# A change to a kernel

A Trainium2 kernel in raw Bass. Each change is traced through the code before it is run; then its result is given, and at the end why.

## The kernel

This version passes the check below. Parts that the changes do not touch are left out, as marked.

~~~python
from contextlib import ExitStack
import concourse.bass as bass
from concourse import mybir
FP32 = mybir.dt.float32
INT32 = mybir.dt.int32
ALU = mybir.AluOpType
ACT = mybir.ActivationFunctionType
AX = mybir.AxisListType
P = 128
TILES = 8
SLOTS = 5
RING = 3
WIN = 72
FAR = 2.0 ** 50
NEG = -1e30
SLOPE = 0.2
EPS = 1e-5
CB = 4
def gnn(nc, x, src, dst, edge_attr, w0, att_src, att_dst, bias0, w_pre, b_pre, w1, b1, w2, b2, out):
    N, D = x.shape
    E = src.shape[0]
    GE = P * TILES
    GROUPS = -(-E // GE)
    ROUNDS = (GROUPS - 1) // SLOTS
    LAST = GROUPS - 1
    LAST_E = E - LAST * GE
    LAST_T = next(t for t in range(1, TILES + 1) if LAST_E % t == 0 and LAST_E // t <= P)
# ... lines 28 to 30 left out
    CN = CB * P
    CHUNKS = -(-N // CN)
    LAST_N = N - (CHUNKS - 1) * CN
    assert LAST_N <= P and CHUNKS % RING == 1
    FULL = N // P
    NP = CHUNKS * CN
    assert NP >= N + WIN
    TG = GROUPS // 2
    assert GROUPS == 2 * TG and TG <= P
    DUE = 16
    assert CHUNKS <= DUE
    MAXW = -(-(N - 1) // WIN)
    BITS = N.bit_length()
    ctx = ExitStack()
    with ctx:
        def sb(name, shape, dt=FP32):
            return ctx.enter_context(nc.sbuf_tensor(name, shape, dt))
        def sem(name):
            return ctx.enter_context(nc.semaphore(name))
        def sems(name, n):
            return [sem(f"{name}{i}") for i in range(n)]
        table0 = nc.dram_tensor("table0", (N, D2), FP32, kind="Internal").ap()
        table1 = nc.dram_tensor("table1", (N, D), FP32, kind="Internal").ap()
        iota = sb("iota", [P, NP], mybir.dt.int16)
# ... lines 55 to 57 left out
        x1 = sb("x1", [P, NP // P, D])
# ... lines 59 to 62 left out
        onehot = sb("onehot", [P, SLOTS, TILES * WIN])
# ... lines 64 to 76 left out
        ident = sb("ident", [P, P])
# ... lines 78 to 91 left out
        xs = sb("xs", [P, RING, CB * D])
# ... lines 93 to 95 left out
        rowt = sb("rowt", [P, RING, CB * D2])
# ... lines 97 to 106 left out
        low = sb("low", [TG, 2])
# ... lines 108 to 113 left out
        run = sb("run", [1, GROUPS])
        win_tab = sb("win_tab", [1, 3, GROUPS], INT32)
        group_no = sb("group_no", [TG, 2], INT32)
        chunk_end = sb("chunk_end", [TG, CHUNKS - 1], INT32)
        begun = sb("begun", [TG, CHUNKS - 1, 2])
        begun_col = sb("begun_col", [2 * (CHUNKS - 1), 1])
        since = sb("since", [1, CHUNKS - 1])
        ready = onehot[0:1, :, :].rearrange("p s n -> p (s n)")[:, 0:ROUNDS * (CHUNKS - 1)]\
            .rearrange("p (r c) -> p r c", c=CHUNKS - 1)
        ready_n = sb("ready_n", [1, ROUNDS + 2])
        due_tab = sb("due_tab", [1, ROUNDS + 1], INT32)
        bank = [ctx.enter_context(nc.psum_tensor(f"bank{i}", [P, 512], FP32)) for i in range(8)]
# ... lines 126 to 142 left out
        s_v = sem("s_v")
# ... lines 144 to 165 left out
        m_kc = sem("m_kc")
# ... lines 167 to 169 left out
        m_st = sem("m_st")
# ... lines 171 to 181 left out
        f_st = sem("f_st")
        f_v = sem("f_v")
        class Edge:
            def __init__(self, n):
                self.src = sems(f"e{n}_src", SLOTS)
                self.dst = sems(f"e{n}_dst", SLOTS)
                self.attr = sems(f"e{n}_attr", SLOTS)
                self.rows = sems(f"e{n}_rows", SLOTS)
                self.go = sem(f"e{n}_go")
                self.free = sem(f"e{n}_free")
                self.pad = sem(f"e{n}_pad")
                self.acc = sem(f"e{n}_acc")
                self.v = sem(f"e{n}_v")
        class Top:
            def __init__(self, n):
                self.top = sem(f"{n}_top")
                self.topt = sem(f"{n}_topt")
                self.away = sem(f"{n}_away")
                self.diag = sem(f"{n}_diag")
                self.topb = sem(f"{n}_topb")
                self.score = sem(f"{n}_score")
                self.w = sem(f"{n}_w")
        e0, e1 = Edge(0), Edge(1)
        t0, tx = Top("t0"), Top("tx")
# ... lines 206 to 211 left out
        p_acc0, px_acc0 = bank[2][0:D1, 0:WIN], bank[5][0:D1, 0:WIN]
        p_node, p_node2 = bank[6], bank[7]
        p_line = bank[7][0:1, 0:2 * GROUPS]
        p_begun = bank[7][0:2 * (CHUNKS - 1), 2 * GROUPS:2 * GROUPS + TG]
        p_since = bank[7][0:1, 0:2 * (CHUNKS - 1)]
        p_acc1, px_acc1 = [bank[i][0:D, 0:WIN] for i in range(SLOTS)], bank[5][0:D, 0:WIN]
        assert SLOTS <= 5
        def by_tile(t):
            return t.rearrange("p (j n) -> p j n", j=TILES)
        def rows0(u):
            return rows[:, u, :].rearrange("p (j d) -> p j d", j=TILES)
        def rows1(u):
            return rows[:, u, 0:TILES * D].rearrange("p (j d) -> p j d", j=TILES)
        def over_tiles(t):
            return t[:, None, :].broadcast_to([P, TILES, WIN])
        def over_window(t):
            return t[:, :, None].broadcast_to([P, TILES, WIN])
        def by_block(t, w=D):
            return t[:, 0:CB * w].rearrange("p (b d) -> p b d", d=w)
        def columns(c):
            return bass.ds(c * CN, CN)
        def groups(eng, body, after_round=None):
            with eng.Fori(0, ROUNDS) as it:
                for u in range(SLOTS):
                    body(it * SLOTS + u, it, u)
                if after_round:
                    after_round(it)
            return body(LAST, ROUNDS, 0)
        due_regs = {}
        def due(eng, k, body):
            packed = eng.value_load(due_tab[0:1, bass.ds(k, 1)], min_val=0, max_val=CHUNKS * DUE)
            with eng.If((packed & (DUE - 1)) > 0):
                if eng not in due_regs:
                    due_regs[eng] = eng.alloc_register("due"), eng.alloc_register("chunk")
                n_reg, chunk_reg = due_regs[eng]
                eng.reg_alu(n_reg, packed, DUE - 1, ALU.bitwise_and)
                eng.reg_alu(chunk_reg, packed, DUE.bit_length() - 1, ALU.logical_shift_right)
                with eng.Fori(0, eng.snap(n_reg, min_val=0, max_val=CHUNKS - 1)):
                    body(eng.snap(chunk_reg, min_val=0, max_val=CHUNKS - 2))
                    eng.reg_add(chunk_reg, chunk_reg, 1)
        def rest(eng, body):
            due(eng, ROUNDS, body)
            body(CHUNKS - 1, 1)
        def nodes(c, blocks):
            return bass.ds(c * CN, blocks * P)
        def chunks(eng, *stages, enter=None):
            most = max(lead for lead, _ in stages)
            rounds = (CHUNKS - most) // RING
            def peeled(t):
                for lead, body in stages:
                    c = t + lead
                    if 0 <= c < CHUNKS:
                        body(c, c % RING, c // RING)
            for t in range(-most, 0):
                peeled(t)
            if enter:
                enter()
            with eng.Fori(0, rounds) as it:
                for u in range(RING):
                    for lead, body in stages:
                        body(it * RING + (u + lead), (u + lead) % RING, it + (u + lead) // RING)
            for t in range(rounds * RING, CHUNKS):
                peeled(t)
        def gathered(g, it):
            return 16 * (TILES * it + (LAST_T if g is LAST else TILES))
        class Steps:
            def __init__(self, eng, s, base, most):
                self.eng, self.s, self.base, self.n, self.most = eng, s, base, 0, most
            def step(self, ins):
                self.n += 1
                assert self.n <= self.most
                ins.then_inc(self.s, 1)
            def wait(self, n=None):
                self.eng.wait_ge(self.s, self.base + (n or self.n))
            def link(self, ins):
                self.step(ins)
                self.wait()
            def done(self):
                assert self.n == self.most
        block = ctx.enter_context(nc.Block())
        @block.sync
        def _(sp):
            sp.dma_start(w0x[0:D, 0:D], w0).then_inc(s_w0, 16)
            sp.dma_start(att[:, 0:1], att_src.rearrange("(d a) -> d a", a=1)).then_inc(s_w0, 16)
            sp.dma_start(att[:, 1:2], att_dst.rearrange("(d a) -> d a", a=1)).then_inc(s_w0, 16)
            for i, (a, b) in enumerate(parts):
                sp.dma_start(x1[:, a * CB:b * CB, :], x[a * CN:b * CN, :].rearrange("(b p) d -> p b d", p=P))\
                    .then_inc(s_x[i], 16)
            sp.wait_ge(s_fill, 1)
            sp.dma_start(x1[0:LAST_N, (CHUNKS - 1) * CB, :], x[(CHUNKS - 1) * CN:N, :]).then_inc(s_x[-1], 16)
            for i, (a, b) in enumerate(parts):
                sp.wait_ge(s_x[i], 16)
                sp.sem_inc(a_in, b - a)
            sp.wait_ge(s_x[-1], 16)
            sp.sem_inc(a_in, 1)
            def store_table():
                with sp.Fori(0, CHUNKS // RING) as it:
                    for u in range(RING):
                        c = it * RING + u
                        sp.wait_ge(a_rowc, c + 1)
                        sp.dma_start(table0[bass.ds(c * CN, CN), :].rearrange("(b p) d -> p b d", p=P),
                                     by_block(rowt[:, u, :], D2)).then_inc(a_st[u], 16)
                sp.wait_ge(a_rowc, CHUNKS)
                sp.dma_start(table0[(CHUNKS - 1) * CN:N, :], rowt[0:LAST_N, 0, 0:D2]).then_inc(a_st[0], 16)
            def load_edges(e, attrs):
                def body(g, it, u):
                    n, t = (LAST_E, LAST_T) if g is LAST else (GE, TILES)
                    m = n // t
                    sp.wait_ge(e.free, g + 1)
                    sp.dma_start(src_i[0:m, u, 0:t], src[bass.ds(g * GE, n)].rearrange("(p j) -> p j", j=t))\
                        .then_inc(e.src[u], 16)
                    if g is LAST:
                        sp.dma_start(dst_i[:, u, :], no_node[:, :]).then_inc(e.pad, 16)
                        sp.wait_ge(e.pad, 16)
                    sp.dma_start(dst_i[0:m, u, 0:t], dst[bass.ds(g * GE, n)].rearrange("(p j) -> p j", j=t))\
                        .then_inc(e.dst[u], 16)
                    if attrs:
                        sp.dma_start(attr[0:m, u, 0:t * D],
                                     edge_attr[bass.ds(g * GE, n), :].rearrange("(p j) d -> p (j d)", j=t))\
                            .then_inc(e.attr[u], 16)
                return body
            store_table()
            groups(sp, load_edges(e0, False))
            sp.wait_ge(e0.free, GROUPS + SLOTS)
            groups(sp, load_edges(e1, True))
        @block.gpsimd
        def _(pool):
            pool.memset(ident[:, :], 0.0).then_inc(s_const, 1)
            pool.wait_ge(s_const, 1)
            pool.affine_select(out=ident[:, :], in_=ident[:, :], compare_op=ALU.not_equal, fill=1.0,
                               base=0, pattern=[[-1, P]], channel_multiplier=1).then_inc(s_const, 1)
            pool.iota(group_no[:, :], pattern=[[TG, 2]], base=1, channel_multiplier=1)
            pool.iota(chunk_end[:, :], pattern=[[CN, CHUNKS - 1]], base=CN, channel_multiplier=0)
            pool.iota(steps_i[:, :], pattern=[[WIN, MAXW]], base=WIN, channel_multiplier=0).then_inc(s_const, 1)
            pool.iota(iota[:, :], pattern=[[1, NP]], base=0, channel_multiplier=0).then_inc(s_const, 1)
            pool.wait_ge(s_const, 4)
            pool.memset(acc[D:D1, :], 1.0).then_inc(s_const, 1)
            def gather(e, table, width):
                def body(g, it, u):
                    pool.wait_ge(e.src[u], 16 * (it + 1))
                    pool.sem_inc(e.go, 1)
                    for j in range(LAST_T if g is LAST else TILES):
                        pool.indirect_dma_start(rows[:, u, j * width:(j + 1) * width], None, table,
                                                bass.IndirectOffsetOnAxis(ap=src_i[:, u, j:j + 1], axis=0))\
                            .then_inc(e.rows[u], 16)
                return body
            for u in range(RING):
                pool.wait_ge(a_st[u], 16 * (1 + CHUNKS // RING + (u == 0)))
            groups(pool, gather(e0, table0, D2))
            pool.wait_ge(m_st, 16 * (CHUNKS + 1))
            groups(pool, gather(e1, table1, D))
        @block.scalar
        def _(act):
            act.dma_start(dsts[:, 0, :], dst[0:TG * GE].rearrange("(p e) -> p e", e=GE)).then_inc(s_dsts, 16)
            act.dma_start(dsts[0:TG - 1, 1, :], dst[TG * GE:LAST * GE].rearrange("(p e) -> p e", e=GE))\
                .then_inc(s_dsts, 16)
# ... lines 368 to 372 left out
            act.dma_start(dsts[TG - 1:TG, 1, tail:GE].rearrange("p (a b) -> p a b", b=rep),
                          dst[E - rep:E].rearrange("(p a b) -> p a b", p=1, a=1)
                          .broadcast_to([1, (GE - tail) // rep, rep])).then_inc(s_dsts, 16)
            act.dma_start(w_prex[0:D, :], w_pre).then_inc(s_w, 16)
            act.dma_start(w_prex[D:D1, :], b_pre.rearrange("(a d) -> a d", a=1)).then_inc(s_w, 16)
# ... lines 378 to 383 left out
            def turned(c, u, r):
                act.wait_ge(a_t, c + 1)
                act.activation(colw[0:D, u, :], bank[u][0:D, :], ACT.Copy).then_inc(a_tc, 1)
            def columns0(c, u, r):
                act.wait_ge(a_h, c + 1)
                act.activation(acc[0:D, columns(c)], bank[6][0:D, :], ACT.Copy).then_inc(a_hc, 1)
                act.wait_ge(a_col, c + 1)
                act.activation(adst[:, columns(c)], bank[u][:, :], ACT.Copy)
                act.activation(zcol[:, u, :], bank[3 + u][:, :], ACT.Copy, scale=SLOPE).then_inc(a_colc, 1)
# ... lines 393 to 396 left out
            def away(g, it, u):
                first = act.value_load(win_tab[0:1, 0, bass.ds(g, 1)], min_val=0, max_val=(MAXW + 1) << BITS)
                act.reg_alu(act_lo, first, (1 << BITS) - 1, ALU.bitwise_and)
                lo = act.snap(act_lo, min_val=0, max_val=N - 1)
                act.wait_ge(e0.dst[u], 16 * (it + 1))
                act.activation(far_dst[:, u, :], dst_i[:, u, :], ACT.Copy, scale=-FAR).then_inc(e0_far, 1)
                act.wait_ge(e0_far, g + 1)
                for j in range(TILES):
                    last = act.activation(by_tile(onehot[:, u, :])[:, j, :], iota[:, bass.ds(lo, WIN)], ACT.Square,
                                          scale=FAR, bias=far_dst[:, u, j:j + 1])
                last.then_inc(t0.away, 1)
            act_lo = act.alloc_register("window")
            def weights(g, it, u):
                if g is not LAST:
                    away(g + 1, it + (u + 1) // SLOTS, (u + 1) % SLOTS)
                act.wait_ge(t0.score, g + 1)
                act.activation(fade[:, u, :], drop[:, :], ACT.Exp)
                act.activation(onehot[:, u, :], score[:, :], ACT.Exp).then_inc(t0.w, 1)
                further = act.value_load(win_tab[0:1, 1, bass.ds(g, 1)], min_val=0, max_val=MAXW)
                with act.If(further > 0):
# ... lines 417 to 419 left out
                        act.activation(fade_x[:, :], drop[:, :], ACT.Exp)
                        act.activation(onehot_x[:, :], score[:, :], ACT.Exp).then_inc(tx.w, 1)
            act.wait_ge(s_tab, 2)
            def middle(c, blocks=CB):
                act.wait_ge(m_rden, c + 1)
                for b in range(blocks):
                    last = act.activation(rowu[:, 0, b * D:(b + 1) * D], p_node[:, b * D1:b * D1 + D], ACT.Tanh,
                                          scale=rden[:, 0, b:b + 1])
                last.then_inc(m_th, 1)
                act.wait_ge(m_var, c + 1)
                act.activation(var[:, 1, 0:blocks], var[:, 0, 0:blocks], ACT.Sqrt).then_inc(m_dev, 1)
                act.wait_ge(m_x1t, c + 1)
                act.activation(colw[0:D, 0, 0:blocks * P], p_node2[0:D, 0:blocks * P], ACT.Copy).then_inc(m_colw, 1)
                act.wait_ge(m_h, c + 1)
                act.wait_ge(m_st, 16 * (c + 1))
                act.activation(rowt[:, 0, 0:blocks * D], p_node2[:, 0:blocks * D], ACT.Gelu).then_inc(m_g, 1)
                act.wait_ge(m_g, c + 1)
                store(table1, c, blocks).then_inc(m_st, 16)
                act.activation(x1[:, bass.ds(c * CB, blocks), :], by_block(xs[:, 0, :])[:, 0:blocks, :], ACT.Copy)\
                    .then_inc(m_kept, 1)
            def store(dram, c, blocks):
                if blocks == CB:
                    return act.dma_start(dram[bass.ds(c * CN, CN), :].rearrange("(b p) d -> p b d", p=P),
                                         by_block(rowt[:, 0, :]))
                return act.dma_start(dram[c * CN:N, :], rowt[0:LAST_N, 0, 0:D])
            act.sem_inc(t0.w, 1)
            act.sem_inc(m_st, 16)
            act.sem_inc(f_st, 16)
            away(0, 0, 0)
            groups(act, weights, lambda it: due(act, it, middle))
            rest(act, middle)
            def final(c, blocks=CB):
                act.wait_ge(f_y1, c + 1)
                act.activation(colw[0:D, 0, 0:blocks * P], p_node[0:D, 0:blocks * P], ACT.Gelu, bias=b1s[:, 0:1])\
                    .then_inc(f_g1, 1)
                act.wait_ge(f_y2, c + 1)
                act.activation(colv[0:D, 0, 0:blocks * P], p_node2[0:D, 0:blocks * P], ACT.Gelu, bias=b2s[:, 0:1])\
                    .then_inc(f_g2, 1)
                act.wait_ge(f_st, 16 * (c + 1))
                act.wait_ge(f_var, c + 1)
                act.activation(var[:, 1, 0:blocks], var[:, 0, 0:blocks], ACT.Sqrt).then_inc(f_dev, 1)
                act.wait_ge(f_o, c + 1)
                store(out, c, blocks).then_inc(f_st, 16)
            with act.Fori(0, ROUNDS) as it:
                due(act, it, final)
            rest(act, final)
            act.wait_ge(f_st, 16 * (CHUNKS + 1))
        @block.tensor
        def _(pe):
            pe.wait_ge(s_w0, 16 * 3)
            pe.wait_ge(s_const, 2)
            pe.wait_ge(s_fill, 2)
            pe.transpose(bank[7][0:D, 0:D], w0x[0:D, 0:D], ident[0:D, 0:D]).then_inc(s_prep, 1)
            pe.wait_ge(s_prepc, 1)
            pe.matmul(bank[7][0:D, 128:130], w0t[:, :], att[:, :], start=True, stop=True).then_inc(s_prep, 1)
            pe.wait_ge(s_prepc, 2)
            def turn(c, u, r):
                pe.wait_ge(a_x, c + 1)
                for b in range(CB):
                    last = pe.transpose(bank[u][0:D, b * P:(b + 1) * P], xs[:, u, b * D:(b + 1) * D], ident[:, :])
                last.then_inc(a_t, 1)
            def project(c, u, r):
                pe.wait_ge(a_tc, c + 1)
                for b in range(CB):
                    last = pe.matmul(bank[3 + u][:, b * D2:(b + 1) * D2], colw[:, u, b * P:(b + 1) * P], w0x[:, :],
                                     start=True, stop=True)
                last.then_inc(a_row, 1)
# ... lines 487 to 492 left out
            pe.transpose(p_begun, begun[:, :, :].rearrange("p c k -> p (c k)"), ident[0:TG, 0:TG])\
                .then_inc(s_line, 1)
            pe.wait_ge(s_begun, 1)
            pe.matmul(p_since, begun_col[:, :], ident[0:2 * (CHUNKS - 1), 0:2 * (CHUNKS - 1)], start=True, stop=True)\
                .then_inc(s_since, 1)
            def by_column(c, u, r):
                xt = peak[0:D, columns(c)]
                pe.wait_ge(a_peak, c + 1)
                pe.wait_ge(a_hc, c + 1)
                pe.matmul(bank[6][0:D, :], w0x[0:D, 0:D], xt, start=True, stop=True).then_inc(a_h, 1)
                pe.matmul(bank[u][:, :], w0dst[:, :], xt, start=True, stop=True)
                pe.matmul(bank[3 + u][:, :], w0both[:, :], xt, start=True, stop=True).then_inc(a_col, 1)
            pe.wait_ge(a_rowc, CHUNKS)
            pe.wait_ge(a_keep, CHUNKS)
            chunks(pe, (0, by_column))
            pe.wait_ge(a_peak, CHUNKS + RING)
            pe.matmul(p_acc0, zeros[:, 0:D1], zeros[:, 0:WIN], start=True, stop=True).then_inc(e0.acc, 1)
            pe.wait_ge(s_tab, 2)
            def spread_top(t, top_t, topb, n):
                pe.wait_ge(t.top, n)
                pe.transpose(top_t, top[:, :], ident[:, :]).then_inc(t.topt, 1)
                pe.wait_ge(t.diag, n)
                pe.matmul(topb, ones[0:WIN, :], top_diag[:, :], start=True, stop=True).then_inc(t.topb, 1)
            def window_sum(total, weights, u, tiles):
                for j in tiles:
                    last = pe.matmul(total, rows0(u)[:, j, 0:D1], by_tile(weights)[:, j, :],
                                     start=j == 0, stop=j == TILES - 1)
                return last
            def attend(g, it, u):
# ... lines 522 to 528 left out
                if g is not LAST and u == SLOTS - 1:
                    due(pe, it, middle)
                pe.wait_ge(t0.w, g + 2)
                pe.wait_ge(e0.free, g + SLOTS)
                window_sum(p_acc0, onehot[:, u, :], u, range(TILES // 2))
                if g is not LAST:
                    spread_top(t0, p_top, p_topb, g + 2)
                window_sum(p_acc0, onehot[:, u, :], u, range(TILES // 2, TILES)).then_inc(e0.acc, 1)
            def middle(c, blocks=CB):
                pe.wait_ge(m_col, c + 1)
                for b in range(blocks):
                    last = pe.matmul(p_node[:, b * D1:(b + 1) * D1], colv[:, 0, b * P:(b + 1) * P], turn_b[:, :],
                                     start=True, stop=True)
                last.then_inc(m_t, 1)
                pe.wait_ge(m_x1, c + 1)
                for b in range(blocks):
                    last = pe.transpose(p_node2[0:D, b * P:(b + 1) * P], xs[:, 0, b * D:(b + 1) * D], ident[:, :])
                last.then_inc(m_x1t, 1)
                pe.wait_ge(m_colw, c + 1)
                for b in range(blocks):
                    last = pe.matmul(p_node2[:, b * D:(b + 1) * D], colw[:, 0, b * P:(b + 1) * P], w_prex[:, :],
                                     start=True, stop=True)
                last.then_inc(m_h, 1)
# ... lines 552 to 555 left out
            rest(pe, middle)
            pe.matmul(p_acc1[SLOTS - 1], zeros[:, 0:D], zeros[:, 0:WIN], start=True, stop=True).then_inc(e1.acc, 1)
            def window1(total, hot, u, counted):
                for j in range(TILES):
                    last = pe.matmul(total, rows1(u)[:, j, :], by_tile(hot)[:, j, :],
                                     start=j == 0, stop=j == TILES - 1)
                last.then_inc(counted, 1)
            def gather_sum(g, it, u):
                pe.wait_ge(e1_hot, g + 1)
                pe.wait_ge(e1_msg, g + 1)
                window1(p_acc1[u], onehot[:, u, :], u, e1.acc)
                further = pe.value_load(win_tab[0:1, 1, bass.ds(g, 1)], min_val=0, max_val=MAXW)
                with pe.If(further > 0):
                    before = pe.value_load(win_tab[0:1, 2, bass.ds(g, 1)], min_val=0, max_val=GROUPS * MAXW)
                    with pe.Fori(0, further) as k:
                        pe.wait_ge(x1_hot, before + k + 1)
                        window1(px_acc1, onehot_x[:, :], u, x1_acc)
            def final(c, blocks=CB):
                pe.wait_ge(f_go, c + 1)
                pe.matmul(p_node[0:D, 0:blocks * P], w1s[:, :], acc[0:D, nodes(c, blocks)], start=True, stop=True)\
                    .then_inc(f_y1, 1)
                pe.wait_ge(f_g1, c + 1)
                pe.matmul(p_node2[0:D, 0:blocks * P], w2s[:, :], colw[0:D, 0, 0:blocks * P], start=True, stop=True)\
                    .then_inc(f_y2, 1)
                pe.wait_ge(f_s, c + 1)
                for b in range(blocks):
                    last = pe.transpose(p_node[:, b * D:(b + 1) * D], colv[0:D, 0, b * P:(b + 1) * P],
                                        ident[0:D, 0:D])
                last.then_inc(f_t, 1)
# ... lines 585 to 587 left out
        def _(v):
# ... lines 589 to 614 left out
            def stage(c, u, r):
                v.wait_ge(a_in, c + 1)
                v.tensor_copy(by_block(xs[:, u, :]), x1[:, bass.ds(c * CB, CB), :]).then_inc(a_x, 1)
            def keep_turned(c, u, r):
                v.wait_ge(a_tc, c + 1)
                v.tensor_copy(peak[0:D, columns(c)], colw[0:D, u, :]).then_inc(a_keep, 1)
            def copy_out(c, u, r):
                v.wait_ge(a_row, c + 1)
                v.wait_ge(a_st[u], 16 * (r + 1))
                v.tensor_copy(rowt[:, u, :], bank[3 + u][:, 0:CB * D2]).then_inc(a_rowc, 1)
            def spans():
                v.wait_ge(s_dsts, 64)
                v.wait_ge(s_const, 3)
                v.tensor_reduce(low[:, :], dsts[:, :, :], AX.X, ALU.min)
                v.tensor_reduce(high[:, :], dsts[:, :, :], AX.X, ALU.max).then_inc(s_v, 1)
                v.wait_ge(s_v, 3)
                v.tensor_tensor(high[:, :], high[:, :], low[:, :], ALU.subtract).then_inc(s_v, 1)
                v.wait_ge(s_v, 4)
                v.tensor_tensor(more[:, :, :], high[:, :, None].broadcast_to([TG, 2, MAXW]),
                                steps_i[:, None, :].broadcast_to([TG, 2, MAXW]), ALU.is_ge).then_inc(s_v, 1)
                v.tensor_tensor(begun[:, :, :], low[:, None, :].broadcast_to([TG, CHUNKS - 1, 2]),
                                chunk_end[:, :, None].broadcast_to([TG, CHUNKS - 1, 2]), ALU.is_lt).then_inc(s_v, 1)
                v.wait_ge(s_v, 6)
                v.tensor_tensor(begun[:, :, :], begun[:, :, :], group_no[:, None, :].broadcast_to([TG, CHUNKS - 1, 2]),
                                ALU.mult)
                v.tensor_reduce(extra[:, :], more[:, :, :], AX.X, ALU.add).then_inc(s_tab0, 1)
            chunks(v, (0, keep_turned), (0, copy_out), (3, stage), enter=spans)
            v.sem_inc(a_peak, RING)
# ... lines 643 to 647 left out
            v.scalar_tensor_tensor(win_tab[:, 0, :], line[:, 1, :], float(1 << BITS), line[:, 0, :], ALU.mult, ALU.add)
            v.tensor_tensor_scan(upto[:, :], run[:, :], line[:, 1, :], 0.0, ALU.mult, ALU.add).then_inc(s_v, 1)
            v.wait_ge(s_v, 7)
            v.tensor_tensor(win_tab[:, 2, :], upto[:, :], line[:, 1, :], ALU.subtract).then_inc(s_tab, 1)
            v.wait_ge(s_since, 1)
            v.wait_ge(s_const, 5)
            v.tensor_reduce(since[:, :], p_since.rearrange("p (c k) -> p c k", k=2), AX.X, ALU.max).then_inc(s_v, 1)
            v.wait_ge(s_v, 8)
            v.tensor_tensor(ready[:, :, :], since[:, None, :].broadcast_to([1, ROUNDS, CHUNKS - 1]),
                            iota[0:1, SLOTS - 1:GROUPS - 1:SLOTS][:, :, None].broadcast_to([1, ROUNDS, CHUNKS - 1]),
                            ALU.is_le).then_inc(s_v, 1)
            v.memset(ready_n[:, 0:1], 0.0)
            v.memset(ready_n[:, ROUNDS + 1:ROUNDS + 2], CHUNKS - 1.0)
            v.wait_ge(s_v, 9)
            v.tensor_reduce(ready_n[:, 1:ROUNDS + 1], ready[:, :, :], AX.X, ALU.add).then_inc(s_v, 1)
            v.wait_ge(s_v, 10)
            v.scalar_tensor_tensor(due_tab[:, :], ready_n[:, 0:ROUNDS + 1], DUE - 1.0, ready_n[:, 1:ROUNDS + 2],
                                   ALU.mult, ALU.add).then_inc(s_tab, 1)
            v.wait_ge(s_tab, 2)
            def peaks(c, u, r):
                v.wait_ge(a_colc, c + 1)
                v.tensor_tensor(peak[:, columns(c)], bank[3 + u][:, :], zcol[:, u, :], ALU.max).then_inc(a_peak, 1)
            chunks(v, (0, peaks))
            v.wait_ge(a_peak, CHUNKS + RING)
# ... lines 672 to 674 left out
            def load_window(g):
                return v.value_load(win_tab[0:1, 0, bass.ds(g, 1)], min_val=0, max_val=(MAXW + 1) << BITS)
            windows = {}
            def set_window(before, now, u):
                if u == 0:
                    v.reg_mov(prev_reg, before)
                    v.reg_mov(now_reg, now)
                else:
                    windows["before"], windows["now"] = before, now
            def window(u, name):
                if u == 0:
                    windows["before"] = v.snap(prev_reg, min_val=0, max_val=N - 1)
                    windows["now"] = v.snap(now_reg, min_val=0, max_val=(MAXW + 1) << BITS)
                now = windows["now"]
                lo_reg, further_reg = v.alloc_register(f"lo_{name}"), v.alloc_register(f"further_{name}")
                v.reg_alu(lo_reg, now, (1 << BITS) - 1, ALU.bitwise_and)
                v.reg_alu(further_reg, now, BITS, ALU.logical_shift_right)
                lo = v.snap(lo_reg, True, min_val=0, max_val=N - 1)
                further = v.snap(further_reg, True, min_val=0, max_val=MAXW)
                return lo, further, windows["before"]
            def scores(st, lo, u):
                st.link(v.tensor_tensor(by_tile(other[:, :]), over_window(dst_i[:, u, :]),
                                        over_tiles(iota[:, bass.ds(lo, WIN)]), ALU.not_equal))
                st.link(v.scalar_tensor_tensor(by_tile(other[:, :]), by_tile(other[:, :]), NEG,
                                               over_window(rows0(u)[:, :, D1]), ALU.mult, ALU.add))
            def largest(t):
                v.tensor_reduce(top[:, :], other[:, :].rearrange("p (j n) -> p n j", j=TILES), AX.X, ALU.max)\
                    .then_inc(t.top, 1)
            def shift(st, lo):
                st.step(v.tensor_tensor(by_tile(score[:, :]), by_tile(other[:, :]),
                                        over_tiles(adst[:, bass.ds(lo, WIN)]), ALU.add))
# ... lines 706 to 724 left out
            STEPSX = 11
# ... lines 726 to 761 left out
            def normed(st, y, blocks, made, rooted, n, to, given):
                for b in range(blocks):
                    last = v.bn_stats(bst[:, b, :], y[:, b, :])
                st.link(last)
                v.sem_inc(s_mark, 1)
                for b in range(blocks):
                    last = v.bn_aggr(mv[:, 0, 2 * b:2 * b + 2], bst[:, b, :])
                st.link(last)
                here = slice(0, blocks)
                v.tensor_scalar(var[:, 0, here], mv[:, 0, :].rearrange("p (b k) -> p b k", k=2)[:, here, 1], EPS, None,
                                ALU.add).then_inc(made, 1)
                v.wait_ge(rooted, n)
                st.link(v.reciprocal(rstd[:, 0, here], var[:, 1, here]))
                st.link(v.scalar_tensor_tensor(newton[:, here], var[:, 0, here], -0.5, rstd[:, 0, here],
                                               ALU.mult, ALU.mult))
                st.link(v.tensor_tensor(newton[:, here], newton[:, here], rstd[:, 0, here], ALU.mult))
                st.link(v.scalar_tensor_tensor(rstd[:, 0, here], newton[:, here], 1.5, rstd[:, 0, here],
                                               ALU.add, ALU.mult))
                for b in range(blocks):
                    last = v.tensor_scalar(to[:, b, :], y[:, b, :], mv[:, 0, 2 * b:2 * b + 1], rstd[:, 0, b:b + 1],
                                           ALU.subtract, ALU.mult)
                last.then_inc(given, 1)
            def middle(c, blocks=CB):
                st = Steps(v, m_v, c * 8, 8)
                v.tensor_copy(colv[:, 0, 0:blocks * P], acc[:, nodes(c, blocks)]).then_inc(m_col, 1)
                v.wait_ge(m_t, c + 1)
                st.link(v.tensor_scalar(den[:, 0, 0:blocks], by_block(p_node[:, :], D1)[:, 0:blocks, D], 1e-16, None,
                                        ALU.add))
                v.reciprocal(rden[:, 0, 0:blocks], den[:, 0, 0:blocks]).then_inc(m_rden, 1)
                v.wait_ge(m_th, c + 1)
                y = by_block(rowu[:, 0, :])[:, 0:blocks, :]
                st.link(v.tensor_tensor(y, y, x1[:, bass.ds(c * CB, blocks), :], ALU.add))
                normed(st, y, blocks, m_var, m_dev, c + 1, by_block(xs[:, 0, :]), m_x1)
                v.wait_ge(m_colw, c + 1)
                v.sem_inc(s_mark, 1)
                v.tensor_copy(acc[0:D, nodes(c, blocks)], colw[0:D, 0, 0:blocks * P]).then_inc(m_kc, 1)
                v.wait_ge(m_kc, c + 1)
                st.done()
            def middle_due(it):
                v.wait_ge(e0.free, it * SLOTS + 2 * SLOTS - 1)
                due(v, it, middle)
            set_window(0, load_window(0), 0)
            prev = groups(v, attend, middle_due)
            v.wait_ge(e0.acc, GROUPS + 1)
            v.tensor_tensor(acc[:, bass.ds(prev, WIN)], acc[:, bass.ds(prev, WIN)], fade[:, 0, :], ALU.mult).then_inc(s_v, 1)
            v.wait_ge(s_v, 11)
            v.tensor_tensor(acc[:, bass.ds(prev, WIN)], acc[:, bass.ds(prev, WIN)], p_acc0, ALU.add).then_inc(e0.free, 1)
            v.wait_ge(e0.free, GROUPS + SLOTS)
            rest(v, middle)
            v.wait_ge(m_kc, CHUNKS)
            def message(g, it, u):
                lo, further, prev = window(u, f"1_{u}_{g is LAST}")
                v.wait_ge(e1.dst[u], 16 * (it + 1))
                v.tensor_tensor(by_tile(onehot[:, u, :]), over_window(dst_i[:, u, :]),
                                over_tiles(iota[:, bass.ds(lo, WIN)]), ALU.is_equal).then_inc(e1_hot, 1)
                v.wait_ge(e1.rows[u], gathered(g, it))
                v.wait_ge(e1.attr[u], 16 * (it + 1))
                v.tensor_tensor(rows[:, u, 0:TILES * D], rows[:, u, 0:TILES * D], attr[:, u, :], ALU.mult)\
                    .then_inc(e1_msg, 1)
                v.wait_ge(e1.free, g + SLOTS - 1)
                v.wait_ge(e1.acc, g + 1)
                here = bass.ds(prev, WIN)
                v.tensor_tensor(acc[0:D, here], acc[0:D, here], p_acc1[(u - 1) % SLOTS], ALU.add).then_inc(e1.free, 1)
                after = None if g is LAST else load_window(g + 1)
                with v.If(further > 0):
                    before = v.value_load(win_tab[0:1, 2, bass.ds(g, 1)], min_val=0, max_val=GROUPS * MAXW)
                    v.reg_mov(at_reg, lo)
                    with v.Fori(0, further) as k:
                        v.reg_add(at_reg, at_reg, WIN)
                        at = v.snap(at_reg, min_val=0, max_val=N - 1)
                        v.tensor_tensor(by_tile(onehot_x[:, :]), over_window(dst_i[:, u, :]),
                                        over_tiles(iota[:, bass.ds(at, WIN)]), ALU.is_equal).then_inc(x1_hot, 1)
                        v.wait_ge(x1_acc, before + k + 1)
                        v.wait_ge(e1.free, g + SLOTS)
                        v.tensor_tensor(acc[0:D, bass.ds(at, WIN)], acc[0:D, bass.ds(at, WIN)], px_acc1, ALU.add)\
                            .then_inc(x1_v, 1)
                        v.wait_ge(x1_v, before + k + 1)
                if g is not LAST:
                    set_window(lo, after, (u + 1) % SLOTS)
                return lo
            def final(c, blocks=CB):
                st = Steps(v, f_v, c * 7, 7)
                v.sem_inc(f_go, 1)
                v.wait_ge(f_g2, c + 1)
                v.tensor_tensor(colv[0:D, 0, 0:blocks * P], colv[0:D, 0, 0:blocks * P], acc[0:D, nodes(c, blocks)],
                                ALU.add).then_inc(f_s, 1)
                v.wait_ge(f_t, c + 1)
                y = by_block(rowu[:, 0, :])[:, 0:blocks, :]
                st.link(v.tensor_tensor(y, by_block(p_node[:, :])[:, 0:blocks, :], x1[:, bass.ds(c * CB, blocks), :],
                                        ALU.add))
                normed(st, y, blocks, f_var, f_dev, c + 1, by_block(rowt[:, 0, :]), f_o)
                v.wait_ge(f_o, c + 1)
                st.done()
            def final_due(it):
                v.wait_ge(e1.free, it * SLOTS + 2 * SLOTS - 1)
                due(v, it, final)
            set_window(0, load_window(0), 0)
            prev = groups(v, message, final_due)
            v.wait_ge(e1.acc, GROUPS + 1)
            v.wait_ge(e1.free, GROUPS + SLOTS - 1)
            v.tensor_tensor(acc[0:D, bass.ds(prev, WIN)], acc[0:D, bass.ds(prev, WIN)], p_acc1[0], ALU.add)\
                .then_inc(e1.free, 1)
            v.wait_ge(e1.free, GROUPS + SLOTS)
            rest(v, final)
_INS = ['x', 'src', 'dst', 'edge_attr_96', 'L0_gnn_W', 'L0_gnn_att_src', 'L0_gnn_att_dst', 'L0_gnn_bias',
        'L1_gnn_W_pre', 'L1_gnn_b_pre', 'L1_gnn_W1', 'L1_gnn_b1', 'L1_gnn_W2', 'L1_gnn_b2']
def kernel(**inputs):
# ... lines 869 to 874 left out
    for name in _INS:
        a = _np.ascontiguousarray(inputs[name])
        arrays[f"in_{name}_dram"] = a
        args.append(nc.dram_tensor(f"in_{name}_dram", a.shape, _mybir.dt.from_np(a.dtype), kind="ExternalInput").ap())
    shape = inputs['x'].shape
    args.append(nc.dram_tensor("out_0_dram", shape, _mybir.dt.float32, kind="ExternalOutput").ap())
# ... lines 881 to 884 left out
~~~

## The check

Each version is built for the chip and then run in the instruction-level simulator with its race detector on. The run must end, and the outputs must be finite and agree with the reference within bounds. A version can fail by a data race, a semaphore race, a deadlock, NaN or inf, wrong values, a read of memory that it has not written, or a refusal by the build. The simulator fills memory that was never written with NaN and refuses most reads of bytes that still belong to an earlier tile.

## Change 1, to the kernel above

~~~diff
--- before.py
+++ after.py
@@ -37,8 +37,14 @@
     assert NP >= N + WIN
     TG = GROUPS // 2
     assert GROUPS == 2 * TG and TG <= P
+    MB = 3
+    MN = MB * P
+    MCHUNKS = -(-(FULL + 1 - CB) // MB)
+    REST_B = FULL + 1 - MCHUNKS * MB
+    assert 1 <= REST_B <= CB
+    STORED = 16 * (MCHUNKS + 2 + (REST_B > 1))
     DUE = 16
-    assert CHUNKS <= DUE
+    assert MCHUNKS < DUE
     MAXW = -(-(N - 1) // WIN)
     BITS = N.bit_length()
     ctx = ExitStack()
@@ -114,12 +120,12 @@
         run = sb("run", [1, GROUPS])
         win_tab = sb("win_tab", [1, 3, GROUPS], INT32)
         group_no = sb("group_no", [TG, 2], INT32)
-        chunk_end = sb("chunk_end", [TG, CHUNKS - 1], INT32)
-        begun = sb("begun", [TG, CHUNKS - 1, 2])
-        begun_col = sb("begun_col", [2 * (CHUNKS - 1), 1])
-        since = sb("since", [1, CHUNKS - 1])
-        ready = onehot[0:1, :, :].rearrange("p s n -> p (s n)")[:, 0:ROUNDS * (CHUNKS - 1)]\
-            .rearrange("p (r c) -> p r c", c=CHUNKS - 1)
+        chunk_end = sb("chunk_end", [TG, MCHUNKS], INT32)
+        begun = sb("begun", [TG, MCHUNKS, 2])
+        begun_col = sb("begun_col", [2 * MCHUNKS, 1])
+        since = sb("since", [1, MCHUNKS])
+        ready = onehot[0:1, :, :].rearrange("p s n -> p (s n)")[:, 0:ROUNDS * MCHUNKS]\
+            .rearrange("p (r c) -> p r c", c=MCHUNKS)
         ready_n = sb("ready_n", [1, ROUNDS + 2])
         due_tab = sb("due_tab", [1, ROUNDS + 1], INT32)
         bank = [ctx.enter_context(nc.psum_tensor(f"bank{i}", [P, 512], FP32)) for i in range(8)]
@@ -212,8 +218,8 @@
         p_acc0, px_acc0 = bank[2][0:D1, 0:WIN], bank[5][0:D1, 0:WIN]
         p_node, p_node2 = bank[6], bank[7]
         p_line = bank[7][0:1, 0:2 * GROUPS]
-        p_begun = bank[7][0:2 * (CHUNKS - 1), 2 * GROUPS:2 * GROUPS + TG]
-        p_since = bank[7][0:1, 0:2 * (CHUNKS - 1)]
+        p_begun = bank[7][0:2 * MCHUNKS, 2 * GROUPS:2 * GROUPS + TG]
+        p_since = bank[7][0:1, 0:2 * MCHUNKS]
         p_acc1, px_acc1 = [bank[i][0:D, 0:WIN] for i in range(SLOTS)], bank[5][0:D, 0:WIN]
         assert SLOTS <= 5
         def by_tile(t):
@@ -239,21 +245,21 @@
             return body(LAST, ROUNDS, 0)
         due_regs = {}
         def due(eng, k, body):
-            packed = eng.value_load(due_tab[0:1, bass.ds(k, 1)], min_val=0, max_val=CHUNKS * DUE)
+            packed = eng.value_load(due_tab[0:1, bass.ds(k, 1)], min_val=0, max_val=(MCHUNKS + 1) * DUE)
             with eng.If((packed & (DUE - 1)) > 0):
                 if eng not in due_regs:
                     due_regs[eng] = eng.alloc_register("due"), eng.alloc_register("chunk")
                 n_reg, chunk_reg = due_regs[eng]
                 eng.reg_alu(n_reg, packed, DUE - 1, ALU.bitwise_and)
                 eng.reg_alu(chunk_reg, packed, DUE.bit_length() - 1, ALU.logical_shift_right)
-                with eng.Fori(0, eng.snap(n_reg, min_val=0, max_val=CHUNKS - 1)):
-                    body(eng.snap(chunk_reg, min_val=0, max_val=CHUNKS - 2))
+                with eng.Fori(0, eng.snap(n_reg, min_val=0, max_val=MCHUNKS)):
+                    body(eng.snap(chunk_reg, min_val=0, max_val=MCHUNKS - 1))
                     eng.reg_add(chunk_reg, chunk_reg, 1)
         def rest(eng, body):
             due(eng, ROUNDS, body)
-            body(CHUNKS - 1, 1)
+            body(MCHUNKS, REST_B)
         def nodes(c, blocks):
-            return bass.ds(c * CN, blocks * P)
+            return bass.ds(c * MN, blocks * P)
         def chunks(eng, *stages, enter=None):
             most = max(lead for lead, _ in stages)
             rounds = (CHUNKS - most) // RING
@@ -341,7 +347,7 @@
             pool.affine_select(out=ident[:, :], in_=ident[:, :], compare_op=ALU.not_equal, fill=1.0,
                                base=0, pattern=[[-1, P]], channel_multiplier=1).then_inc(s_const, 1)
             pool.iota(group_no[:, :], pattern=[[TG, 2]], base=1, channel_multiplier=1)
-            pool.iota(chunk_end[:, :], pattern=[[CN, CHUNKS - 1]], base=CN, channel_multiplier=0)
+            pool.iota(chunk_end[:, :], pattern=[[MN, MCHUNKS]], base=MN, channel_multiplier=0)
             pool.iota(steps_i[:, :], pattern=[[WIN, MAXW]], base=WIN, channel_multiplier=0).then_inc(s_const, 1)
             pool.iota(iota[:, :], pattern=[[1, NP]], base=0, channel_multiplier=0).then_inc(s_const, 1)
             pool.wait_ge(s_const, 4)
@@ -358,7 +364,7 @@
             for u in range(RING):
                 pool.wait_ge(a_st[u], 16 * (1 + CHUNKS // RING + (u == 0)))
             groups(pool, gather(e0, table0, D2))
-            pool.wait_ge(m_st, 16 * (CHUNKS + 1))
+            pool.wait_ge(m_st, STORED)
             groups(pool, gather(e1, table1, D))
         @block.scalar
         def _(act):
@@ -420,7 +426,7 @@
                         act.activation(fade_x[:, :], drop[:, :], ACT.Exp)
                         act.activation(onehot_x[:, :], score[:, :], ACT.Exp).then_inc(tx.w, 1)
             act.wait_ge(s_tab, 2)
-            def middle(c, blocks=CB):
+            def middle(c, blocks=MB):
                 act.wait_ge(m_rden, c + 1)
                 for b in range(blocks):
                     last = act.activation(rowu[:, 0, b * D:(b + 1) * D], p_node[:, b * D1:b * D1 + D], ACT.Tanh,
@@ -434,21 +440,23 @@
                 act.wait_ge(m_st, 16 * (c + 1))
                 act.activation(rowt[:, 0, 0:blocks * D], p_node2[:, 0:blocks * D], ACT.Gelu).then_inc(m_g, 1)
                 act.wait_ge(m_g, c + 1)
-                store(table1, c, blocks).then_inc(m_st, 16)
-                act.activation(x1[:, bass.ds(c * CB, blocks), :], by_block(xs[:, 0, :])[:, 0:blocks, :], ACT.Copy)\
+                store(table1, c, blocks, m_st)
+                act.activation(x1[:, bass.ds(c * MB, blocks), :], by_block(xs[:, 0, :])[:, 0:blocks, :], ACT.Copy)\
                     .then_inc(m_kept, 1)
-            def store(dram, c, blocks):
-                if blocks == CB:
-                    return act.dma_start(dram[bass.ds(c * CN, CN), :].rearrange("(b p) d -> p b d", p=P),
-                                         by_block(rowt[:, 0, :]))
-                return act.dma_start(dram[c * CN:N, :], rowt[0:LAST_N, 0, 0:D])
-            act.sem_inc(t0.w, 1)
-            act.sem_inc(m_st, 16)
-            act.sem_inc(f_st, 16)
+            def store(dram, c, blocks, stored):
+                if c is not MCHUNKS:
+                    act.dma_start(dram[bass.ds(c * MN, MN), :].rearrange("(b p) d -> p b d", p=P),
+                                  by_block(rowt[:, 0, :])[:, 0:MB, :]).then_inc(stored, 16)
+                    return
+                full = blocks - 1
+                if full:
+                    act.dma_start(dram[c * MN:FULL * P, :].rearrange("(b p) d -> p b d", p=P),
+                                  by_block(rowt[:, 0, :])[:, 0:full, :]).then_inc(stored, 16)
+                act.dma_start(dram[FULL * P:N, :], by_block(rowt[:, 0, :])[0:N - FULL * P, full, :]).then_inc(stored, 16)
             away(0, 0, 0)
             groups(act, weights, lambda it: due(act, it, middle))
             rest(act, middle)
-            def final(c, blocks=CB):
+            def final(c, blocks=MB):
                 act.wait_ge(f_y1, c + 1)
                 act.activation(colw[0:D, 0, 0:blocks * P], p_node[0:D, 0:blocks * P], ACT.Gelu, bias=b1s[:, 0:1])\
                     .then_inc(f_g1, 1)
@@ -459,11 +467,11 @@
                 act.wait_ge(f_var, c + 1)
                 act.activation(var[:, 1, 0:blocks], var[:, 0, 0:blocks], ACT.Sqrt).then_inc(f_dev, 1)
                 act.wait_ge(f_o, c + 1)
-                store(out, c, blocks).then_inc(f_st, 16)
+                store(out, c, blocks, f_st)
             with act.Fori(0, ROUNDS) as it:
                 due(act, it, final)
             rest(act, final)
-            act.wait_ge(f_st, 16 * (CHUNKS + 1))
+            act.wait_ge(f_st, STORED)
         @block.tensor
         def _(pe):
             pe.wait_ge(s_w0, 16 * 3)
@@ -493,7 +501,7 @@
             pe.transpose(p_begun, begun[:, :, :].rearrange("p c k -> p (c k)"), ident[0:TG, 0:TG])\
                 .then_inc(s_line, 1)
             pe.wait_ge(s_begun, 1)
-            pe.matmul(p_since, begun_col[:, :], ident[0:2 * (CHUNKS - 1), 0:2 * (CHUNKS - 1)], start=True, stop=True)\
+            pe.matmul(p_since, begun_col[:, :], ident[0:2 * MCHUNKS, 0:2 * MCHUNKS], start=True, stop=True)\
                 .then_inc(s_since, 1)
             def by_column(c, u, r):
                 xt = peak[0:D, columns(c)]
@@ -534,7 +542,7 @@
                 if g is not LAST:
                     spread_top(t0, p_top, p_topb, g + 2)
                 window_sum(p_acc0, onehot[:, u, :], u, range(TILES // 2, TILES)).then_inc(e0.acc, 1)
-            def middle(c, blocks=CB):
+            def middle(c, blocks=MB):
                 pe.wait_ge(m_col, c + 1)
                 for b in range(blocks):
                     last = pe.matmul(p_node[:, b * D1:(b + 1) * D1], colv[:, 0, b * P:(b + 1) * P], turn_b[:, :],
@@ -570,7 +578,7 @@
                     with pe.Fori(0, further) as k:
                         pe.wait_ge(x1_hot, before + k + 1)
                         window1(px_acc1, onehot_x[:, :], u, x1_acc)
-            def final(c, blocks=CB):
+            def final(c, blocks=MB):
                 pe.wait_ge(f_go, c + 1)
                 pe.matmul(p_node[0:D, 0:blocks * P], w1s[:, :], acc[0:D, nodes(c, blocks)], start=True, stop=True)\
                     .then_inc(f_y1, 1)
@@ -632,10 +640,10 @@
                 v.wait_ge(s_v, 4)
                 v.tensor_tensor(more[:, :, :], high[:, :, None].broadcast_to([TG, 2, MAXW]),
                                 steps_i[:, None, :].broadcast_to([TG, 2, MAXW]), ALU.is_ge).then_inc(s_v, 1)
-                v.tensor_tensor(begun[:, :, :], low[:, None, :].broadcast_to([TG, CHUNKS - 1, 2]),
-                                chunk_end[:, :, None].broadcast_to([TG, CHUNKS - 1, 2]), ALU.is_lt).then_inc(s_v, 1)
+                v.tensor_tensor(begun[:, :, :], low[:, None, :].broadcast_to([TG, MCHUNKS, 2]),
+                                chunk_end[:, :, None].broadcast_to([TG, MCHUNKS, 2]), ALU.is_lt).then_inc(s_v, 1)
                 v.wait_ge(s_v, 6)
-                v.tensor_tensor(begun[:, :, :], begun[:, :, :], group_no[:, None, :].broadcast_to([TG, CHUNKS - 1, 2]),
+                v.tensor_tensor(begun[:, :, :], begun[:, :, :], group_no[:, None, :].broadcast_to([TG, MCHUNKS, 2]),
                                 ALU.mult)
                 v.tensor_reduce(extra[:, :], more[:, :, :], AX.X, ALU.add).then_inc(s_tab0, 1)
             chunks(v, (0, keep_turned), (0, copy_out), (3, stage), enter=spans)
@@ -653,11 +661,11 @@
             v.wait_ge(s_const, 5)
             v.tensor_reduce(since[:, :], p_since.rearrange("p (c k) -> p c k", k=2), AX.X, ALU.max).then_inc(s_v, 1)
             v.wait_ge(s_v, 8)
-            v.tensor_tensor(ready[:, :, :], since[:, None, :].broadcast_to([1, ROUNDS, CHUNKS - 1]),
-                            iota[0:1, SLOTS - 1:GROUPS - 1:SLOTS][:, :, None].broadcast_to([1, ROUNDS, CHUNKS - 1]),
+            v.tensor_tensor(ready[:, :, :], since[:, None, :].broadcast_to([1, ROUNDS, MCHUNKS]),
+                            iota[0:1, SLOTS - 1:GROUPS - 1:SLOTS][:, :, None].broadcast_to([1, ROUNDS, MCHUNKS]),
                             ALU.is_le).then_inc(s_v, 1)
             v.memset(ready_n[:, 0:1], 0.0)
-            v.memset(ready_n[:, ROUNDS + 1:ROUNDS + 2], CHUNKS - 1.0)
+            v.memset(ready_n[:, ROUNDS + 1:ROUNDS + 2], float(MCHUNKS))
             v.wait_ge(s_v, 9)
             v.tensor_reduce(ready_n[:, 1:ROUNDS + 1], ready[:, :, :], AX.X, ALU.add).then_inc(s_v, 1)
             v.wait_ge(s_v, 10)
@@ -781,7 +789,7 @@
                     last = v.tensor_scalar(to[:, b, :], y[:, b, :], mv[:, 0, 2 * b:2 * b + 1], rstd[:, 0, b:b + 1],
                                            ALU.subtract, ALU.mult)
                 last.then_inc(given, 1)
-            def middle(c, blocks=CB):
+            def middle(c, blocks=MB):
                 st = Steps(v, m_v, c * 8, 8)
                 v.tensor_copy(colv[:, 0, 0:blocks * P], acc[:, nodes(c, blocks)]).then_inc(m_col, 1)
                 v.wait_ge(m_t, c + 1)
@@ -790,7 +798,7 @@
                 v.reciprocal(rden[:, 0, 0:blocks], den[:, 0, 0:blocks]).then_inc(m_rden, 1)
                 v.wait_ge(m_th, c + 1)
                 y = by_block(rowu[:, 0, :])[:, 0:blocks, :]
-                st.link(v.tensor_tensor(y, y, x1[:, bass.ds(c * CB, blocks), :], ALU.add))
+                st.link(v.tensor_tensor(y, y, x1[:, bass.ds(c * MB, blocks), :], ALU.add))
                 normed(st, y, blocks, m_var, m_dev, c + 1, by_block(xs[:, 0, :]), m_x1)
                 v.wait_ge(m_colw, c + 1)
                 v.sem_inc(s_mark, 1)
@@ -808,7 +816,7 @@
             v.tensor_tensor(acc[:, bass.ds(prev, WIN)], acc[:, bass.ds(prev, WIN)], p_acc0, ALU.add).then_inc(e0.free, 1)
             v.wait_ge(e0.free, GROUPS + SLOTS)
             rest(v, middle)
-            v.wait_ge(m_kc, CHUNKS)
+            v.wait_ge(m_kc, MCHUNKS + 1)
             def message(g, it, u):
                 lo, further, prev = window(u, f"1_{u}_{g is LAST}")
                 v.wait_ge(e1.dst[u], 16 * (it + 1))
@@ -839,7 +847,7 @@
                 if g is not LAST:
                     set_window(lo, after, (u + 1) % SLOTS)
                 return lo
-            def final(c, blocks=CB):
+            def final(c, blocks=MB):
                 st = Steps(v, f_v, c * 7, 7)
                 v.sem_inc(f_go, 1)
                 v.wait_ge(f_g2, c + 1)
@@ -847,7 +855,7 @@
                                 ALU.add).then_inc(f_s, 1)
                 v.wait_ge(f_t, c + 1)
                 y = by_block(rowu[:, 0, :])[:, 0:blocks, :]
-                st.link(v.tensor_tensor(y, by_block(p_node[:, :])[:, 0:blocks, :], x1[:, bass.ds(c * CB, blocks), :],
+                st.link(v.tensor_tensor(y, by_block(p_node[:, :])[:, 0:blocks, :], x1[:, bass.ds(c * MB, blocks), :],
                                         ALU.add))
                 normed(st, y, blocks, f_var, f_dev, c + 1, by_block(rowt[:, 0, :]), f_o)
                 v.wait_ge(f_o, c + 1)
~~~

### Trace

1. The diff, in order.
 - Constants: adds `MB = 3`, `MN = 384`, `MCHUNKS`, `REST_B`, `STORED`, and the assertion `MCHUNKS < DUE`.
 - Buffers: `chunk_end`, `begun`, `begun_col`, `since` and `ready` are sized by `MCHUNKS`.
 - PSUM: `p_begun` and `p_since` in bank 7 are resized.
 - Helpers: `due` and `rest` get new bounds, and `nodes` steps by `MN`.
 - Pool: the `chunk_end` iota uses `MN`, and the wait before the second gather becomes `STORED`.
 - Scalar: `middle` and `final` default to `MB`; `store` takes a semaphore and may issue two DMAs at the end. The three lines `act.sem_inc(t0.w, 1)`, `act.sem_inc(m_st, 16)` and `act.sem_inc(f_st, 16)` are in the minus lines.
 - Tensor: the `p_since` matmul shape and the block defaults.
 - Vector: `begun` and `ready` shapes, the value of the `ready_n` memset, the x1 indices, and the `m_kc` wait.

2. Do the new chunks tile the nodes? `assert LAST_N <= P` with `CN = 512` gives, for a partial last block, FULL + 1 = 4·(CHUNKS − 1) + 1 blocks. N is not printed, so CHUNKS = 13 serves as an example permitted by `CHUNKS % RING == 1`: 49 blocks, MCHUNKS = ceil(45/3) = 15, REST_B = 49 − 45 = 4. The chunks are blocks 0–2, 3–5, a middle one at c = 7 with 21–23, c = 14 with 42–44, and the rest 45–48. All 49 are covered once, and x1 has NP/P = 52 blocks. The assertions 1 ≤ 4 ≤ CB and 15 < 16 hold for this size. At CHUNKS = 10 the numbers are 37, 11 and 4.

3. Does the packed table still decode? `due_tab` is ready_n[k]·15 + ready_n[k+1], that is 16·first + count, with count at most 15. The mask 15 and the shift `DUE.bit_length() - 1` = 4 recover both. The largest value, 16·15 + 0 = 240, is below `(MCHUNKS + 1) * DUE` = 256. The last chunk number from `due` is 14 = MCHUNKS − 1. The memset `float(MCHUNKS)` ends the table at 15. This decodes.

4. Shapes: 2·MCHUNKS = 30 partitions for `begun_col`, `p_begun` and the identity slice, under 128. `p_since` is 30 columns of one bank. `chunk_end` is written by the iota over exactly MCHUNKS columns, and its Vector reader waits on `s_const` 3, as printed in `spans`. The `low` values are compared against ends of 384, 768, and so on, matching `nodes(c, blocks)`. A middle operates only on chunks whose end lies at or below every later group's low, so the smaller pitch does not alter the rule.

5. Does `store` pick the right branch? `due` passes a snapped register value, so `c is not MCHUNKS` is true and one DMA of three blocks is issued. `rest` passes the object `MCHUNKS` itself, so the identity test is false: full = 3, one DMA for blocks 45–47 and one for rows `FULL * P:N`. Each adds 16. The three-dimensional slices have matching shapes on both sides, and both stay within `by_block(rowt[:, 0, :])`, which has four blocks.

6. The total on `m_st`: MCHUNKS stores plus two in the rest give 16·(15 + 2) = 272 in the example. `STORED` = 16·(15 + 2 + 1) = 288. Question: where does the other 16 come from? In the old text it was `act.sem_inc(m_st, 16)`, as the old final wait `16 * (CHUNKS + 1)` for CHUNKS stores confirms. That old count also shows that nothing in unseen lines was adding a further 16. The new text has no such line: `store` replaces it in the hunk, and the following context is `away(0, 0, 0)`.

7. Is the removal real and not a move? The hunk says 21 old lines and 23 new ones. Counted: 10 context lines with 11 removed gives 21; 10 context with 13 added gives 23. The ten new lines of `store` contain no `sem_inc`, and no other hunk adds one. The priming is gone.

8. What does that do to Scalar's `middle`? At c = 0 it runs `act.wait_ge(m_st, 16 * (c + 1))`, needing 16, and only afterwards issues `store(table1, c, blocks, m_st)`, whose completion supplies the first 16. The wait depends on a DMA that the same in-order instruction stream issues later. For c = 0 the value is 0 and stays 0. The old prime made it 16, so that chunk c waited for the store of chunk c − 1. If no chunk is ever due inside the rounds, `rest` still runs them all from 0, so this is met on any input.

9. The same holds for `f_st`: `act.wait_ge(f_st, 16 * (c + 1))` precedes `store(out, c, blocks, f_st)`. It would stop at c = 0 as well, if reached.

10. `t0.w` is earlier still. PE in `attend(g)` waits `pe.wait_ge(t0.w, g + 2)`. The printed increments are one per `weights(g)`. With the prime, attend(0) passed after weights(0): 1 + 1 = 2. Now it needs weights(1), which first does `act.wait_ge(t0.score, 2)`. A printed call producing the top for the next group is `spread_top(t0, p_top, p_topb, g + 2)`, inside the same attend(0) after the wait. The Vector code making the second score is partly left out, so that loop is likely but not read in full. At the end it needs no unseen line on the count side: attend(LAST) asks GROUPS + 1, and GROUPS calls of `weights` give only GROUPS in what is printed.

11. Could something else fail before? The setup phase writes the same banks and buffers under the same waits as before, only resized. A missing increment makes waits stricter, so it does not expose an access that was ordered. Removing the increments leaves no new wait that two different increments can meet: the two rest DMAs on `m_st` and `f_st` are awaited only in their full sum. The kernel size could trip `MCHUNKS < DUE` at CHUNKS = 16, but no printed line gives N.

12. Weighing: the `m_st` circle is complete in printed lines and holds on every schedule. The `t0.w` shortage is probably what stops the run first, in the first group of the attention phase, with PE, then Vector and Scalar, waiting on each other. Both are the same outcome. Indices, table packing and store shapes hold in the traced size. The forecast is that the run will not end.

Verdict before the run: it deadlocks (chance of passing: 3 in 100).

### Result

The version deadlocked.

~~~text
DeadlockException: Deadlock detected!
simulate(): machine quiescent with 11 timeline(s) still parked — deadlock:
  Core 0: ACT waits for DVE, DVE waits for ACT.
  The program has branches, so an instruction said to be still to come may never run.
  Core 0: ACT is stuck at I-757 (Activation, kernel.py:419): t0_score (Sem218) is 0 and must be >= 1. DVE I-2917 (TensorTensor, kernel.py:726) would add 1, but comes 14 instructions after I-5034, where DVE is stuck; 5 more instructions would add to it.
  Core 0: DVE is stuck at I-5034 (FusedRegOps, just before kernel.py:712): t0_w (Sem219) is 0 and must be >= 1. ACT I-758 (Activation, kernel.py:420) would add 1, but comes 1 instruction after I-757, where ACT is stuck; 5 more instructions would add to it.
  Core 0: PL is stuck at I-387 (EventSemaphore, just before kernel.py:360): e0_src4 (Sem167) is 0 and must be >= 16. SP I-162 (DMACopy, kernel.py:327) would add 16, but comes 1 instruction after I-4845, where SP is stuck.
  Core 0: PE is stuck at I-1585 (Matmult, kernel.py:523): t0_diag (Sem216) is 0 and must be >= 1. DVE I-2899 (TensorScalarPtr, kernel.py:718) would add 1, but comes 4 instructions after I-5034, where DVE is stuck; 5 more instructions would add to it.
  Core 0: SP is stuck at I-4845 (FusedRegOps, just before kernel.py:327): e0_free 
~~~

## Trying a fix

Steps 7 to 10 found it. DVE needs `t0_w` at 1 and it is 0; ACT's first increment waits behind `t0_score`, which DVE would raise later. The removed `act.sem_inc(t0.w, 1)` broke this circle. A repair supplies it and the `m_st` and `f_st` primes.

~~~diff
--- before.py
+++ after.py
@@ -454,4 +454,7 @@
                                   by_block(rowt[:, 0, :])[:, 0:full, :]).then_inc(stored, 16)
                 act.dma_start(dram[FULL * P:N, :], by_block(rowt[:, 0, :])[0:N - FULL * P, full, :]).then_inc(stored, 16)
+            act.sem_inc(t0.w, 1)
+            act.sem_inc(m_st, 16)
+            act.sem_inc(f_st, 16)
             away(0, 0, 0)
             groups(act, weights, lambda it: due(act, it, middle))
~~~

The prime lets DVE pass its wait for `t0_w` at 1, and `attend(LAST)` then gets GROUPS + 1. The other two let `middle` and `final` pass at c = 0, and `STORED` becomes exact: one prime, MCHUNKS stores and one or two in `rest`. No buffer grows. The three-block chunks have not yet run, so a race in their left-out users or a wrong value could still appear, but the printed counts and shapes agree. Chance of passing: 90 in 100.

The patched version passed the check.

The pass confirms that the run ends with all three starting counts back and that the three-block chunks give values within bounds; the patched version was not run on a chip. The patch cures the fault and gives up no part of the new chunking. Only `t0.w` was seen to stop a run: the primes of `m_st` and `f_st` were not tested alone, though printed waits need both. The Vector wait on `t0.w` stands in left-out lines, so its count of 1 is known from the message alone.

## Why change 1 failed

The rule comes from the code: a wait for c + 1 counts in trip c, ahead of its own producer's increment of that trip, can be met in the first trip only by a starting count. Before the change, the three `sem_inc` lines ahead of `away(0, 0, 0)` supplied it. A chip would hang too: the Trainium skill's page "Debugging Trainium Hangs" names unsatisfiable semaphore waits as a cause.

The trace in hindsight. The forecast was right. Steps 6 to 8 decided it: 16·(15 + 2) = 272 against `STORED` = 288, and the removed lines, recounted as 10 context with 11 removed and 13 added. Step 10 found the shortage on `t0.w` that the run met.

Step 12 is false in "with PE, then Vector and Scalar, waiting on each other": the named circle is ACT and DVE only, and PE is stuck on `t0_diag` >= 1. Step 10's route through PE, partly a guess over left-out lines, is not the one that the message reports. Step 10 is also false in calling `spread_top` a call producing the top: it waits for `t.top`, which Vector's `largest` raises.

The result settles that `t0.w` stops the run first.

To carry over. When a helper is rewritten, check every removed line beside it for starting increments: for each wait that comes before its own producer, in one engine's stream or round a circle of engines as with `t0.w` here, find who supplies the first count.
